# A change to a kernel

A Trainium2 kernel in raw Bass. Each change is traced through the code before it is run; then its result is given, and at the end why.

## The inputs

From the reference program:

~~~python
kernel_name = 'mk_conv_attn_hybrid_d2_conv_nchw768_r2_216f9c'
~~~

The reference program's inputs, by name, type and shape:

~~~text
x: float32 [8, 384, 32, 32]
L0_conv_proj_w: float32 [384, 384, 3, 3]
L0_conv_proj_b: float32 [384]
L0_conv_off_w: float32 [18, 384, 3, 3]
L0_conv_off_b: float32 [18]
L0_conv_mask_w: float32 [9, 384, 3, 3]
L0_conv_mask_b: float32 [9]
L0_conv_gamma: float32 [384]
L0_conv_beta: float32 [384]
L1_attn_w_qkv: float32 [384, 1152]
L1_attn_w_ln: float32 [384]
L1_attn_w_proj: float32 [384, 384]
L1_ffn_Wq: float32 [384, 384]
L1_ffn_bq: float32 [384]
L1_ffn_Wk: float32 [384, 384]
L1_ffn_bk: float32 [384]
L1_ffn_Wv: float32 [384, 384]
L1_ffn_bv: float32 [384]
L1_ffn_Wr: float32 [384, 12]
L1_ffn_br: float32 [12]
L1_ffn_Wo: float32 [384, 384]
L1_ffn_bo: float32 [384]
L1_ffn_ln_g: float32 [384]
L1_ffn_ln_b: float32 [384]
~~~

## The kernel

This version passes the check below. Parts that the changes do not touch are left out, as marked.

~~~python
from contextlib import ExitStack
import numpy as np
import concourse.bass as bass
from concourse import mybir
from concourse.alu_op_type import AluOpType as ALU
ACT = mybir.ActivationFunctionType
AX = mybir.AxisListType
F32 = mybir.dt.float32
BF16 = mybir.dt.bfloat16
U32 = mybir.dt.uint32
P = 128
BATCH, C, SIDE = 8, 384, 32
PIX = SIDE * SIDE
CH = C // P
TAPS = 9
TILES = PIX // P
BLOCKS = BATCH * TILES
GROUP = 4
GROUPS = BLOCKS // GROUP
# ... lines 20 to 24 left out
LEAD = SIDE + 1
IMG_ROWS = PIX + LEAD
HEADS, HD = 12, 32
KEPT = 6
ROUND = float(3 * 2 ** 22)
MASKED = -1e30
def shape_constants():
# ... lines 32 to 47 left out
    before = np.arange(HEADS)[None, :] < np.arange(HEADS)[:, None]
    quarter = np.arange(P)[:, None] % 32 == np.arange(3 * TAPS)[None, :]
    return {
# ... lines 51 to 53 left out
        "before": np.tile(before.astype(f), (P, 1, 1)),
        "rot_cos": np.tile(cos, (1, HEADS)).astype(f),
        "rot_sin": np.tile(sin, (1, HEADS)).astype(f),
        "causal": np.where(p[None, :] <= p[:, None], f(0), f(MASKED)).astype(f),
        "ident": np.eye(P, dtype=f),
# ... lines 59 to 62 left out
class Chain:
    def __init__(self, eng, sem, base):
        self.eng, self.sem, self.base, self.n = eng, sem, base, 0
    def step(self, ins, apart=False):
        self.n += 1
        ins.then_inc(self.sem, 1)
        self.eng.wait_ge(self.sem, self.base + self.n)
        if apart:
            self.eng.nop(nofuse=True)
def build(nc, io):
    x_img = io["x"].rearrange("b (o p) h w -> b p o (h w)", p=P)
    out_img = io["out"].rearrange("b (o p) h w -> b p o (h w)", p=P)
    table = nc.dram_tensor("corner_table", (BATCH * IMG_ROWS, CORNERS * C), F32, kind="Internal").ap()
    tokens = nc.dram_tensor("tokens", (BLOCKS, P, C), F32, kind="Internal").ap()
    with ExitStack() as whole:
        def sem(name):
            return whole.enter_context(nc.semaphore(name))
        def sb(stack, name, shape, dt=F32):
            return stack.enter_context(nc.sbuf_tensor(name, [P] + shape, dt))
        def bank(stack, name, dt=F32, width=512):
            return stack.enter_context(nc.psum_tensor(name, [P, width], dt))
        ident = sb(whole, "ident", [P])
        neg_half = sb(whole, "neg_half", [BLOCKS])
        token_stats = sb(whole, "token_stats", [BLOCKS, 2])
        token_rstd = sb(whole, "token_rstd", [BLOCKS])
        with ExitStack() as layers:
            y = sb(layers, "y", [BLOCKS, CH, P])
            conv_stats = sb(layers, "conv_stats", [CH, GROUPS, 6])
            with ExitStack() as conv:
                tap_index = nc.dram_tensor("tap_index", (GROUPS, P, TAPS * GROUP), U32, kind="Internal").ap()
                corner_w = nc.dram_tensor("corner_w", (GROUPS, P, CORNERS * TAPS * GROUP), F32, kind="Internal").ap()
                w_conv = sb(conv, "b_w", [TAPS, CH, C])
                b_conv = sb(conv, "b_b", [CH])
                conv_consts = sem("conv_consts")
                offsets_and_table(nc, io, sem, sb, bank, x_img, table, ident, tap_index, corner_w, neg_half, y, w_conv,
# ... lines 98 to 105 stand in the diff
    NOUT = 3 * TAPS
    QUARTER = 32
    HALF = PIX // 2
    with ExitStack() as mem:
        x_in = [sb(mem, f"a_x{u}", [CH, PIX]) for u in range(2)]
        size = CH * PADW * PADW
        y_flat = y[:].rearrange("p n o q -> p (n o q)")
        xpad = [y_flat[:, u * size:(u + 1) * size].rearrange("p (o h w) -> p o h w", o=CH, h=PADW)
                for u in range(2)]
# ... lines 115 to 129 left out
        shift = sb(mem, "a_shift", [CH])
# ... lines 131 to 139 left out
        place = [sb(mem, f"a_place{u}", [2, TAPS, GROUP], U32) for u in range(2)]
        corner = [sb(mem, f"a_corner{u}", [2, CORNERS, TAPS, GROUP]) for u in range(2)]
        row = sb(mem, "a_row", [TILES, TAPS])
        gps = bank(mem, "a_gps")
        cps = [bank(mem, f"a_cps{f}") for f in range(2)]
        offps = [bank(mem, f"a_offps{u}") for u in range(2)]
        tps = [bank(mem, f"a_tps{u}") for u in range(2)]
        consts = sem("a_consts")
        cleared = sem("a_cleared")
        x_loaded = [sem(f"a_x_loaded{u}") for u in range(2)]
# ... lines 150 to 171 left out
        with nc.Block() as block:
            @block.sync
            def _(sp):
                def load_x(j, u, first=False):
                    if not first:
                        sp.wait_ge(tp_ready, TILES * (2 * j + u - 1))
                        sp.wait_ge(padded, 2 * j + u - 1)
                    sp.dma_start(x_in[u][:], x_img[2 * j + u]).then_inc(x_loaded[u], 16)
                load_x(0, 0, first=True)
                sp.dma_start(same_group[:], io["same_group"]).then_inc(consts, 16)
                sp.dma_start(ident[:], io["ident"]).then_inc(consts, 16)
                sp.dma_start(w_off[:], io["w_off"]).then_inc(consts, 16)
                sp.dma_start(b_off[:], io["b_off"]).then_inc(consts, 16)
                sp.dma_start(add_quarters[:], io["add_quarters"]).then_inc(consts, 16)
                sp.dma_start(tap_pos[:], io["tap_pos"]).then_inc(consts, 16)
                sp.dma_start(table_row0[:], io["table_row0"]).then_inc(consts, 16)
                load_x(0, 1, first=True)
                sp.wait_ge(cleared, 4)
                for s, d in enumerate(CORNER_SHIFT):
                    for first, many in ((0, LEAD - d), (LEAD - d + PIX, d)):
                        if many:
                            sp.dma_start(img_rows[first:first + many, :, s * C:(s + 1) * C],
                                         tok[0][0:many]).then_inc(gaps_filled, 16)
                sp.dma_start(w_conv[:], io["w_conv"]).then_inc(conv_consts, 16)
                sp.dma_start(b_conv[:], io["b_conv"]).then_inc(conv_consts, 16)
# ... lines 197 to 204 left out
                def turn(j, u, more):
                    if more:
                        load_x(j + 1, u)
                    sp.wait_ge(tp_free, TILES * (2 * j + u + 1) + 2)
                    for s, d in enumerate(CORNER_SHIFT):
                        first = (2 * j + u) * IMG_ROWS + LEAD - d
                        dst = table[bass.ds(first, PIX), s * C:(s + 1) * C].rearrange("(t p) c -> p t c", p=P)
                        sp.dma_start(dst, tok[u]).then_inc(table_written[u], 16)
# ... lines 213 to 229 left out
            def _(pool):
                nc.gpsimd.memset(tok[0], 0.0).then_inc(cleared, 1)
                nc.gpsimd.memset(neg_half[:], -0.5).then_inc(cleared, 1)
# ... lines 233 to 235 left out
                def turn(j, u):
                    n = 2 * j + u
                    pool.wait_ge(var_ready, n + 1)
                    nc.gpsimd.tensor_tensor(rstd[:], gvar[:], neg_half[:, 0:CH], ALU.pow).then_inc(rstd_ready, 1)
                    pool.wait_ge(xn_ready, n + 1)
                    pool.nop(nofuse=True)
                    for o in range(CH):
                        last = nc.gpsimd.tensor_copy(xpad[u][:, o, 1:1 + SIDE, 1:1 + SIDE],
                                                     x_in[u][:, o].rearrange("p (h w) -> p h w", w=SIDE))
                    last.then_inc(padded, 1)
# ... lines 246 to 249 left out
            def _(dve):
                for u in range(2):
                    dve.sem_inc(table_written[u], 1)
                    dve.sem_inc(places_written[u], 1)
                dve.sem_inc(tp_free, 2)
                dve.wait_ge(consts, 16 * NCONST)
                def statistics(j, u):
                    n = 2 * j + u
                    c = Chain(dve, fchain, 7 * n)
                    dve.wait_ge(x_loaded[u], 16 * (j + 1))
# ... lines 260 to 268 left out
                    nc.vector.tensor_tensor(stat[:, :, 1], stat[:, :, 1], mv[:, :, 1], ALU.add).then_inc(stats_ready, 1)
                    assert c.n == 3
                def norm(j, u):
# ... lines 272 to 278 left out
                    nc.vector.tensor_scalar(gvar[:], gvar[:], 1e-5, None, ALU.add).then_inc(var_ready, 1)
# ... lines 280 to 284 left out
                def places(j, u):
# ... lines 286 to 291 left out
                    dve.sem_inc(raw_ready, 1)
# ... lines 293 to 339 left out
            def _(act):
                def normalise(j, u):
                    n = 2 * j + u
                    act.wait_ge(norm_ready, n + 1)
                    for o in range(CH):
                        last = nc.scalar.activation(x_in[u][:, o], x_in[u][:, o], ACT.Identity,
                                                    bias=norm_shift[u][:, o:o + 1], scale=norm_scale[u][:, o:o + 1])
                    last.then_inc(xn_ready, 1)
                def tokens_out(j, u):
                    n = 2 * j + u
                    act.wait_ge(table_written[u], 16 * CORNERS * j + 1)
                    for i in range(TILES):
                        act.wait_ge(tp_ready, TILES * n + i + 1)
                        nc.scalar.activation(tok[u][:, i], tps[i % 2][:, 0:C], ACT.Copy).then_inc(tp_free, 1)
                def conv_out(n):
                    for f in range(2):
                        act.wait_ge(conv_psum, 2 * n + f + 1)
                        nc.scalar.activation(part[f][:], cps[f][:], ACT.Copy).then_inc(part_ready, 1)
# ... lines 358 to 379 left out
            def _(pe):
                pe.wait_ge(consts, 16 * NCONST)
# ... lines 382 to 416 left out
                def turn(j, u, following=None):
                    n = 2 * j + u
                    conv(n, u, 0)
                    if following is not None:
                        front(n + 1)
                    conv(n, u, 1)
                    if following is not None:
                        turn_tokens(*following)
                    offsets(n, u)
# ... lines 426 to 432 left out
def deform_conv(nc, io, sem, sb, bank, table, ident, tap_index, corner_w, y, conv_stats, w_conv, b_conv, conv_consts):
# ... lines 434 to 438 left out
    with ExitStack() as mem:
# ... lines 440 to 444 left out
        tps = [bank(mem, f"b_tps{u}") for u in range(2)]
# ... lines 446 to 452 left out
        tps_free = sem("b_tps_free")
# ... lines 454 to 458 left out
        with nc.Block() as block:
            @block.sync
            def _(sp):
# ... lines 462 to 476 left out
            def _(pool):
# ... lines 478 to 490 left out
            def _(dve):
                dve.sem_inc(transposed, MIXES)
                dve.sem_inc(tps_free, 2)
                dve.sem_inc(sampled_free, 2)
                dve.sem_inc(acc_free, 2)
                dve.sem_inc(mixed, SLOTS)
                dve.wait_ge(conv_consts, 32)
                def take(n, g, is_last=False):
# ... lines 499 to 506 left out
                    dve.sem_inc(acc_free, 1)
# ... lines 508 to 510 left out
                def turn(n, first=False, is_last=False):
                    for t in range(TURN):
                        s, i = divmod(t, GROUP)
                        g, k = divmod(s, TAPS)
                        if t % (TURN // 2) == 0:
                            dve.wait_ge(places_loaded[g], 32 * (n + 1))
                        if k == 2 and i == 0:
                            if g == 1:
                                take(n, 0)
                            elif not first:
                                take(n - 1, 1)
                        c = Chain(dve, chain, 2 * (TURN * n + t))
                        dve.wait_ge(begun, TURN * n + t + 1)
                        src, dst = got[t % SLOTS], mix[t % MIXES]
                        for q in range(1, CORNERS):
                            ins = nc.vector.scalar_tensor_tensor(dst[:], src[:, q * C:(q + 1) * C],
                                                                 weight[g][:, q, k, i:i + 1], dst[:], ALU.mult,
                                                                 ALU.add)
                            if q < CORNERS - 1:
                                c.step(ins)
                        ins.then_inc(mixed, 1)
                turn(0, first=True)
                with dve.Fori(1, BATCH - 1) as n:
# ... lines 534 to 537 left out
            def _(act):
                def begin(n, t):
                    g, k, i = t // (TURN // 2), t // GROUP % TAPS, t % GROUP
# ... lines 541 to 544 left out
                    nc.scalar.activation(mix[t % MIXES][:], got[t % SLOTS][:, 0:C], ACT.Copy,
                                         scale=weight[g][:, 0, k, i:i + 1]).then_inc(begun, 1)
                def evacuate(n, t):
                    s, i = divmod(t, GROUP)
# ... lines 549 to 551 left out
                    nc.scalar.activation(sampled[s % 2][:, :, i * P:(i + 1) * P],
                                         tps[t % 2][:, 0:C].rearrange("p (o q) -> p o q", q=P),
                                         ACT.Copy).then_inc(evacuated, 1)
                    act.wait_ge(evacuated, TURN * n + t + 1)
                    act.sem_inc(tps_free, 1)
                def turn(n, is_last=False):
                    for t in range(TURN):
                        if t + AHEAD < TURN:
                            begin(n, t + AHEAD)
                        elif not is_last:
                            begin(n + 1, t + AHEAD - TURN)
                        evacuate(n, t)
                for t in range(AHEAD):
                    begin(0, t)
                with act.Fori(0, BATCH - 1) as n:
# ... lines 567 to 569 left out
            def _(pe):
                pe.wait_ge(conv_consts, 32)
                def product(n, s, i):
                    g, k = divmod(s, TAPS)
                    if i == 0:
                        if k == 0:
                            pe.wait_ge(acc_free, 2 * n + g + 1)
                        pe.wait_ge(evacuated, GROUP * (STEPS * n + s + 1))
                    pairs = [(co, ci) for co in range(CH) for ci in range(CH)]
                    for co, ci in pairs[i * CH * CH // GROUP:(i + 1) * CH * CH // GROUP]:
# ... lines 580 to 582 left out
                    if i == GROUP - 1:
                        if k == TAPS - 1:
                            last.then_inc(acc_ready, 1)
                            pe.wait_ge(acc_ready, 2 * n + g + 1)
                            pe.sem_inc(sampled_free, 1)
                        else:
                            last.then_inc(sampled_free, 1)
                def turn(n, first=False):
                    for s in range(STEPS):
                        for i in range(GROUP):
                            t = s * GROUP + i
                            pe.wait_ge(mixed, TURN * n + t + SLOTS + 1)
                            pe.wait_ge(tps_free, TURN * n + t + 1)
                            for o in range(CH):
                                last = nc.tensor.transpose(tps[t % 2][:, o * P:(o + 1) * P],
                                                           mix[t % MIXES][:, o * P:(o + 1) * P], ident[:])
                            last.then_inc(transposed, 1)
                            if s:
                                product(n, s - 1, i)
                            elif not first:
                                product(n - 1, STEPS - 1, i)
                turn(0, first=True)
                with pe.Fori(1, BATCH) as n:
# ... lines 606 to 612 stand in the diff
        act_out = [sb(mem, f"c_act{u}", [CH, WIDE]) for u in range(2)]
        gamma = sb(mem, "c_gamma", [CH])
        beta = sb(mem, "c_beta", [CH])
        mv = sb(mem, "c_mv", [CH, 2])
        var = sb(mem, "c_var", [CH])
        rstd = sb(mem, "c_rstd", [CH])
        scale = sb(mem, "c_scale", [CH])
        shift = sb(mem, "c_shift", [CH])
        tst = sb(mem, "c_tst", [GROUP, 6])
        tmv = sb(mem, "c_tmv", [GROUP, 2])
        tvar = sb(mem, "c_tvar", [BLOCKS])
# ... lines 624 to 666 stand in the diff
                    last = nc.vector.bn_aggr(mv[:, o], conv_stats[:, o])
                c.step(last)
                nc.vector.tensor_scalar(var[:], mv[:, :, 1], 1e-5, None, ALU.add).then_inc(var_ready, 1)
                dve.wait_ge(rstd_ready, 1)
# ... lines 671 to 729 stand in the diff
        w_low = sb(mem, "d_w_low", [CH, 3 * C], F32R)
        h_high = sb(mem, "d_h_high", [CH, P], F32R)
        h_low = sb(mem, "d_h_low", [CH, P], F32R)
        v = [sb(mem, f"d_v{u}", [C]) for u in range(2)]
        square = sb(mem, "d_square", [2, C])
        ssq = sb(mem, "d_ssq", [2])
        ms = sb(mem, "d_ms", [2])
        rqk = sb(mem, "d_rqk", [2])
        part_a = sb(mem, "d_part_a", [2, C])
# ... lines 739 to 743 left out
        neg_top = sb(mem, "d_neg_top", [HEADS])
        prob = sb(mem, "d_prob", [HEADS, P])
        psum = sb(mem, "d_psum", [HEADS])
        prob_t = sb(mem, "d_prob_t", [HEADS, P])
        inv = sb(mem, "d_inv", [HEADS])
        mixed = sb(mem, "d_mixed", [C])
        mixed_t = sb(mem, "d_mixed_t", [CH, P])
        tst = sb(mem, "d_tst", [6])
        tmv = sb(mem, "d_tmv", [1, 2])
# ... lines 753 to 759 stand in the diff
        ht_psum = sem("d_ht_psum")
        ht_high = sem("d_ht_high")
        ht_ready = sem("d_ht_ready")
        qk_psum = sem("d_qk_psum")
        v_psum = sem("d_v_psum")
        squared = sem("d_squared")
        v_ready = sem("d_v_ready")
        ms_ready = sem("d_ms_ready")
        rqk_ready = sem("d_rqk_ready")
# ... lines 769 to 788 left out
        token_var = sem("d_token_var")
        token_done = sem("d_token_done")
# ... lines 791 to 793 left out
        ORDER = HALVES[0] + HALVES[1]
        def turns(eng, turn):
            turn(0, 0, False, 2)
            with eng.Fori(0, (BLOCKS - 4) // 2) as j:
                turn(2 * j + 1, 1, True, 2)
                turn(2 * j + 2, 0, True, 2)
            turn(END - 2, 1, True, 2)
            turn(END - 1, 0, True, 1)
            turn(END, 1, True, 0)
# ... lines 803 to 814 stand in the diff
                sp.wait_ge(stored, 16 * BLOCKS)
            @block.gpsimd
            def _(pool):
                pool.wait_ge(consts, 16 * CONSTS)
                nc.gpsimd.tensor_tensor(rot_a[:], rot_a[:], w_ln[:, 0], ALU.mult).then_inc(tables, 1)
                nc.gpsimd.tensor_tensor(rot_b[:], rot_b[:], w_ln[:, 1], ALU.mult).then_inc(tables, 1)
                nc.gpsimd.tensor_copy(ident_lo[:], ident[:]).then_inc(tables, 1)
                for c in range(CH):
                    nc.gpsimd.tensor_copy(causal_lo[:, c], causal[:]).then_inc(tables, 1)
                with pool.Fori(0, BLOCKS) as n:
                    pool.wait_ge(ms_ready, n + 1)
                    nc.gpsimd.tensor_tensor(rqk[:], ms[:], neg_half[:, 0:2], ALU.pow).then_inc(rqk_ready, 1)
                    for w in range(2):
                        pool.wait_ge(parts, 2 * n + w + 1)
                        nc.gpsimd.tensor_tensor(qk[:, w], part_a[:, w], part_b[:, w], ALU.add).then_inc(rotated, 1)
                pool.wait_ge(token_var, 1)
                nc.gpsimd.tensor_tensor(token_rstd[:], tvar[:], neg_half[:], ALU.pow).then_inc(token_done, 1)
            @block.vector
            def _(dve):
                dve.sem_inc(qkt_ready, 2)
                dve.sem_inc(mt_ready, 2)
                dve.sem_inc(out_done, 1)
                dve.wait_ge(tables, 3 + CH)
                def norm(n):
                    blk = bass.ds(n, 1)
                    if not isinstance(n, int) or n:
                        dve.wait_ge(ht_psum, n)
                    nc.vector.tensor_scalar(h[:], y[:, blk].rearrange("p n o q -> p (n o q)"),
                                            token_stats[:, blk, 0], token_rstd[:, blk], ALU.subtract,
# ... lines 844 to 848 left out
                def rotate(n):
                    dve.wait_ge(squared, n + 1)
                    nc.vector.tensor_scalar(ms[:], ssq[:], 1.0 / C, 1e-6, ALU.mult, ALU.add).then_inc(ms_ready, 1)
                    dve.wait_ge(rqk_ready, n + 1)
                    half = "p (h s d) -> p h s d"
                    for w, src in enumerate((b_q, b_k)):
                        nc.vector.scalar_tensor_tensor(part_a[:, w], src[:, 0:C], rqk[:, w:w + 1], rot_a[:],
# ... lines 856 to 858 left out
                        b4 = rot_b[:].rearrange(half, s=2, d=HD // 2)
# ... lines 860 to 889 left out
                def add(n):
                    blk = bass.ds(n, 1)
                    dve.wait_ge(out_psum, n + 1)
                    tok = y[:, blk].rearrange("p n o q -> p (n o q)")
                    nc.vector.tensor_tensor(tok, tok, b_v[:, 0:C], ALU.add).then_inc(bchain, 1)
                    dve.wait_ge(bchain, n + 1)
                    dve.sem_inc(out_done, 1)
                def statistics(n):
                    blk = bass.ds(n, 1)
                    tok = y[:, blk].rearrange("p n o q -> p (n o q)")
                    c = Chain(dve, fchain, 3 * n)
                    c.step(nc.vector.bn_stats(tst[:], tok), apart=True)
                    c.step(nc.vector.bn_aggr(tmv[:, 0], tst[:]))
                    c.step(nc.vector.tensor_copy(token_stats[:, blk], tmv[:]))
                def turn(i, u, project, later):
                    if later == 2:
                        low(i + 2)
                    inverse(i)
                    if project:
                        add(i - 1)
                    divide(i)
                    if project:
                        statistics(i - 1)
                    if later:
                        maxima(i + 1)
                    if later == 2 and (not isinstance(i, int) or i + 3 < BLOCKS):
                        norm(i + 3)
                    if later == 2:
                        rotate(i + 2)
                norm(0)
                dve.wait_ge(w_split, CH)
                for o in range(CH):
                    nc.vector.tensor_tensor(w_low[:, o], w_qkv[:, o], w_high[:, o], ALU.subtract).then_inc(w_split, 1)
# ... lines 923 to 932 left out
                nc.vector.tensor_scalar(tvar[:], token_stats[:, :, 1], 1e-5, None, ALU.add).then_inc(token_var, 1)
            @block.scalar
            def _(act):
                def three(out, src):
                    return nc.scalar.activation(out, src[:, 0:C].rearrange("p (o q) -> p o q", q=P), ACT.Copy)
                def copy_prob(n):
                    act.wait_ge(pt_psum, n + 1)
                    for q in range(CH):
                        nc.scalar.activation(prob_t[:, 4 * q:4 * q + 4], b_s[q][:].rearrange("p (h k) -> p h k", k=P),
                                             ACT.Copy).then_inc(pt_ready, 1)
# ... lines 943 to 952 left out
                def exponentials(n):
                    for half, heads in enumerate(HALVES):
                        act.wait_ge(top_ready, 2 * n + half + 1)
                        for head in heads:
                            c, r = divmod(head, 4)
                            last = nc.scalar.activation(prob[:, head], b_s[r][:, c * P:(c + 1) * P], ACT.Exp,
                                                        bias=neg_top[:, head:head + 1], scale=SCALE,
# ... lines 960 to 966 left out
                def copy_v(n, u):
                    act.wait_ge(v_psum, n + 1)
                    nc.scalar.activation(v[u][:], b_v[:, 0:C], ACT.Copy).then_inc(v_ready, 1)
                def turn(i, u, project, later):
                    if later == 2:
                        copy_h(i + 2)
                    copy_prob(i)
                    if later:
                        copy_qk(i + 1)
                    copy_mixed(i)
                    if later:
                        exponentials(i + 1)
                    if later == 2:
                        squares(i + 2)
                        copy_v(i + 2, u)
                act.wait_ge(consts, 16 * CONSTS)
                for o in range(CH):
                    nc.scalar.activation(w_high[:, o], w_qkv[:, o], ACT.Copy).then_inc(w_split, 1)
# ... lines 985 to 994 left out
            def _(pe):
# ... lines 996 to 1056 left out
                def turn(i, u, before, later):
                    if later == 2:
                        turn_h(i + 2)
                    turn_prob(i)
                    if before:
                        project(i - 1, i + 1 if later else END)
                    mix(i, u)
                    if later:
                        turn_qk(i + 1, last=(later == 1))
                    if not before:
                        pe.wait_ge(v_ready, 2)
                    turn_mixed(i)
                    if later:
                        scores(i + 1)
                    if later == 2:
                        make_qkv(i + 2)
# ... lines 1073 to 1082 left out
def head_attention(nc, io, sem, sb, bank, out_img, tokens, ident, neg_half, token_stats, token_rstd):
    WIDE = KEPT * HD
    SIDES = 2
    LOT = WIDE // SIDES
    SCALE = 1.0 / float(np.sqrt(np.float32(HD)))
    HALF = PIX // 2
    STEPS = TILES
    LAST = BATCH - 1
# ... lines 1091 to 1098 left out
    BQK_AT = W_COLS + HD
    ROW = W_COLS + HD + 1
    RING = 4
# ... lines 1102 to 1125 left out
    FIRST = ([("wt", i) for i in range(9)] + [("bvt", 0)] + [("h", t) for t in range(TILES)] + [("logit", 0), ("x", 0)]
# ... lines 1127 to 1156 left out
    with ExitStack() as mem:
# ... lines 1158 to 1165 left out
        before = sb(mem, "e_before", [HEADS, HEADS])
# ... lines 1167 to 1210 left out
        tst = sb(mem, "e_tst", [6])
        tmv = [sb(mem, f"e_tmv{i}", [2]) for i in range(RING)]
# ... lines 1213 to 1219 left out
        consts = sem("e_consts")
# ... lines 1221 to 1281 left out
        with nc.Block() as block:
            @block.sync
            def _(sp):
                def load_image(n):
                    sp.dma_start(tok[:], img_tokens[n]).then_inc(tok_loaded, 16)
                def load_heads(n, u):
                    sp.wait_ge(heads_picked, n + 1)
                    sp.nop(nofuse=True)
                    for s in range(KEPT):
                        at = sp.value_load(head_at[0:1, s:s + 1], min_val=0, max_val=HEADS - 1)
                        sp.dma_start(w_kept[u][:, s:s + 1], w_all[:, bass.ds(at, 1)]).then_inc(w_loaded, 16)
                def load_output_rows(n, u, used=None):
# ... lines 1294 to 1297 left out
                    for s in range(KEPT):
                        at = sp.value_load(head_at[0:1, s:s + 1], min_val=0, max_val=HEADS - 1)
                        sp.dma_start(wo_kept[u][HD * (s % 3):HD * (s % 3 + 1), s // 3],
                                     wo_rows[bass.ds(at * HD, HD), :]).then_inc(wo_loaded, 16)
# ... lines 1302 to 1334 left out
                def turn(n, u, tail=True, prep=True, load=True):
                    count = Fills(n, ordered(tail, prep))
                    for s in range(KEPT):
                        if s + 2 < KEPT or prep:
                            to, _, slot = owner(n, u, s + 2)
                            stack_up(to, slot)
                        if tail and s >= 2:
                            store(n - 1, 2 * s - 4)
                        if prep and s == 2:
                            load_heads(n + 1, 1 - u)
                        if tail and s >= 2:
                            store(n - 1, 2 * s - 3)
                        if s + 1 < KEPT or prep:
                            to, _, slot = owner(n, u, s + 1)
                            place_row(to, slot)
                        if s == KEPT - 1:
                            load_tail(n)
                            if prep:
                                load_output_rows(n + 1, 1 - u, count.of(("out", TILES - 1)) if tail else None)
                        if load and s == 2:
                            sp.wait_ge(h_ready, TILES * (n + 2))
                            sp.nop(nofuse=True)
                            load_image(n + 2)
                first = Fills(None, FIRST)
                load_image(0)
                sp.dma_start(wo_rows.rearrange("(o p) c -> p o c", p=P), io["w_o"]).then_inc(wo_loaded, 16)
                for dst, name in ((w_t, "w_t"), (w_r, "w_r"), (b_r, "b_r"), (b_vt, "b_v"), (rows, "rows"),
                                  (slot_ids, "slot_ids"), (head_ids, "head_ids"), (before, "before")):
                    sp.dma_start(dst[:], io[name]).then_inc(consts, 16)
                for q in range(4):
                    sp.dma_start(b_quarters[HD * q:HD * (q + 1)],
                                 io["b_qk"].rearrange("(i d) o w -> d i o w", d=HD)).then_inc(consts, 16)
# ... lines 1367 to 1369 left out
                sp.wait_ge(z_free, first.of(("bvt", 0)) + 1)
# ... lines 1371 to 1388 left out
            def _(pool):
# ... lines 1390 to 1397 left out
                def normalise(n, t, z_of):
# ... lines 1399 to 1403 left out
                    nc.gpsimd.tensor_scalar(h[t % 2][:], tok[:, t], img_rstd[:, t:t + 1], img_shift[:, t:t + 1],
                                            ALU.mult, ALU.add).then_inc(h_ready, 1)
                def residual(n, k):
# ... lines 1407 to 1412 left out
                    nc.gpsimd.tensor_scalar(hb[i][:], t_tok[:, k], t_rstd[:, k:k + 1], t_shift[:, k:k + 1],
                                            ALU.mult, ALU.add).then_inc(residual_made, 1)
                    pool.wait_ge(residual_made, TILES * n + k + 1)
                    nc.gpsimd.tensor_tensor(hb[i][:], hb[i][:], rows[:, 0], ALU.add).then_inc(hb_ready, 1)
                def root(n, k):
                    pool.wait_ge(zvar_ready, TILES * n + k + 1)
                    nc.gpsimd.tensor_tensor(zrstd[k % RING][:], zvar[k % RING][:], neg_half[:, 0:1], ALU.pow).then_inc(
                        zrstd_ready, 1)
# ... lines 1421 to 1441 left out
                def turn(n, u, tail=True, prep=True):
                    count = Fills(n, ordered(tail, prep))
                    if prep:
                        statistics(n + 1, img_stats, img_mean, img_rstd, img_shift)
                    if tail:
                        statistics(n - 1, t_stats, t_mean, t_rstd, t_shift)
                    for s in range(KEPT):
                        for c in range(STEPS):
                            if prep:
                                for t in range(TILES):
                                    if H_STEPS[t] == (s, c):
                                        normalise(n + 1, t, count.of(("h", t - 2)) if t >= 2 else None)
                            if tail and residual_of(s, c) is not None:
                                residual(n - 1, residual_of(s, c))
                            if tail and 1 <= s <= 4 and c in (3, 5):
                                root(n - 1, 2 * (s - 1) + c // 5)
                                finish(n - 1, 2 * (s - 1) + c // 5)
                            if prep and (s, c) == (2, 4):
                                scale_heads(n + 1, 1 - u)
# ... lines 1461 to 1464 left out
                first = Fills(None, FIRST)
# ... lines 1466 to 1478 left out
            def _(dve):
# ... lines 1480 to 1621 left out
                def turn(n, u, tail=True, prep=True):
                    count = Fills(n, ordered(tail, prep))
                    for s in range(KEPT):
                        for c in range(STEPS):
                            if c == 5 and (s + 1 < KEPT or prep):
                                to, _, slot = owner(n, u, s + 1)
# ... lines 1628 to 1649 left out
                first = Fills(None, FIRST)
# ... lines 1651 to 1674 left out
            def _(act):
# ... lines 1676 to 1692 left out
                def high_part(n, s, u, z_of):
# ... lines 1694 to 1699 left out
                    nc.scalar.activation(high[:], b_z[:], ACT.Identity,
                                         bias=w_kept[u][:, s, BQK_AT:BQK_AT + 1]).then_inc(high_ready, 1)
# ... lines 1702 to 1724 left out
                def turn(n, u, tail=True, prep=True):
                    count = Fills(n, ordered(tail, prep))
                    for s in range(KEPT):
                        for c in range(STEPS):
                            at = next_tile(n, s, c, prep, LEAD_TILES - 1)
                            if at is not None:
                                sums(*at)
                            if c == 1 and (s or tail):
                                odd_copy(*((n, s - 1) if s else (n - 1, KEPT - 1)))
                            if c == 0 and (s + 2 < KEPT or prep):
                                to, side, slot = owner(n, u, s + 2)
                                high_part(to, slot, side, count.of(("x", s + 2)))
                            if c == 4 and (s + 1 < KEPT or prep):
                                to, _, slot = owner(n, u, s + 1)
                                logarithm(to, slot)
                            exponentials(n, s, c)
                act.wait_ge(consts, 16 * CONSTS)
                first = Fills(None, FIRST)
# ... lines 1743 to 1755 left out
            def _(pe):
# ... lines 1757 to 1854 left out
                def turn(n, u, tail=True, prep=True):
                    count = Fills(n, ordered(tail, prep))
                    for s in range(KEPT):
                        for c in range(STEPS):
                            at = next_tile(n, s, c, prep)
                            if at is not None:
                                next_scores(*at)
                            scores(n, s, c)
                            if c == 0 and s:
                                mix(n, s - 1, u, PAIRS - 1)
                            elif c == 0 and tail:
                                mix(n - 1, KEPT - 1, 1 - u, PAIRS - 1)
                            elif c % 2 == 0 and c:
                                mix(n, s, u, c // 2 - 1)
                            if c == 6 and (s + 3 < KEPT or prep):
                                to, side, slot = owner(n, u, s + 3)
                                begin_x(to, side, slot, count.of(("x", s + 3)))
                            for f in fills(s, c, tail, prep):
                                if f[0] in ("out", "turned"):
                                    fill(n - 1, 1 - u, f, count.of(f))
                                elif f[0] in ("x", "row"):
                                    to, side, slot = owner(n, u, f[1])
                                    fill(to, side, (f[0], slot), count.of(f), begun=(f[0] == "x"))
                                else:
                                    fill(n + 1, 1 - u, f, count.of(f))
                first = Fills(None, FIRST)
# ... lines 1881 to 1892 left out
def kernel(**inputs):
# ... lines 1894 to 1919 left out
    arrays["w_ln"] = _np.tile(_np.stack([ln[order], ln[partner]]), (P, 1, 1))
# ... lines 1921 to 1929 left out
    io, fed = {}, {}
    for name, v in arrays.items():
        v = _np.ascontiguousarray(v)
        fed["in_" + name] = v
        io[name] = nc.dram_tensor("in_" + name, v.shape, _mybir.dt.from_np(v.dtype), kind="ExternalInput").ap()
    io["out"] = nc.dram_tensor("out_0", (BATCH, C, SIDE, SIDE), F32, kind="ExternalOutput").ap()
# ... lines 1936 to 1938 left out
~~~

## The check

Each version is built for the chip and then run in the instruction-level simulator with its race detector on. The run must end, and the outputs must be finite and agree with the reference within bounds. A version can fail by a data race, a semaphore race, a deadlock, NaN or inf, wrong values, a read of memory that it has not written, or a refusal by the build. The simulator fills memory that was never written with NaN and refuses most reads of bytes that still belong to an earlier tile.

## Change 1, to the kernel above

~~~diff
--- before.py
+++ after.py
@@ -98,8 +98,20 @@
                                   b_conv, conv_consts)
                 deform_conv(nc, io, sem, sb, bank, table, ident, tap_index, corner_w, y, conv_stats, w_conv, b_conv,
                             conv_consts)
-            batch_norm_gelu(nc, io, sem, sb, bank, x_img, ident, neg_half, y, conv_stats, token_stats, token_rstd)
-            block_attention(nc, io, sem, sb, bank, ident, neg_half, y, tokens, token_stats, token_rstd)
+            with ExitStack() as blocks:
+                w_qkv = sb(blocks, "d_w_qkv", [CH, 3 * C])
+                w_proj = sb(blocks, "d_w_proj", [CH, C])
+                rot_a = sb(blocks, "d_rot_a", [C])
+                rot_b = sb(blocks, "d_rot_b", [C])
+                w_ln = sb(blocks, "d_w_ln", [2, C])
+                causal = sb(blocks, "d_causal", [P])
+                block_consts = ((w_qkv, "w_qkv"), (w_proj, "w_proj"), (rot_a, "rot_cos"), (rot_b, "rot_sin"),
+                                (w_ln, "w_ln"), (causal, "causal"))
+                consts = sem("d_consts")
+                batch_norm_gelu(nc, io, sem, sb, bank, x_img, ident, neg_half, y, conv_stats, token_stats, token_rstd,
+                                block_consts, consts)
+                block_attention(nc, io, sem, sb, bank, ident, neg_half, y, tokens, token_stats, token_rstd,
+                                [tile for tile, _ in block_consts], consts)
         head_attention(nc, io, sem, sb, bank, out_img, tokens, ident, neg_half, token_stats, token_rstd)
 def offsets_and_table(nc, io, sem, sb, bank, x_img, table, ident, tap_index, corner_w, neg_half, y, w_conv, b_conv,
                       conv_consts):
@@ -606,7 +618,8 @@
                     turn(n)
                 for i in range(GROUP):
                     product(BATCH - 1, STEPS - 1, i)
-def batch_norm_gelu(nc, io, sem, sb, bank, x_img, ident, neg_half, y, conv_stats, token_stats, token_rstd):
+def batch_norm_gelu(nc, io, sem, sb, bank, x_img, ident, neg_half, y, conv_stats, token_stats, token_rstd,
+                    block_consts, block_loaded):
     WIDE = GROUP * P
     with ExitStack() as mem:
         x_in = [sb(mem, f"c_x{u}", [CH, WIDE]) for u in range(2)]
@@ -624,43 +637,86 @@
         tps = [bank(mem, f"c_tps{i}") for i in range(2 * GROUP)]
         consts = sem("c_consts")
         x_loaded = [sem(f"c_x_loaded{u}") for u in range(2)]
-        x_free = sem("c_x_free")
         var_ready = sem("c_var_ready")
         rstd_ready = sem("c_rstd_ready")
         coef_ready = sem("c_coef_ready")
         act_ready = sem("c_act_ready")
         summed = sem("c_summed")
         transposed = sem("c_transposed")
-        tps_free = sem("c_tps_free")
+        measured = sem("c_measured")
+        copied = sem("c_copied")
         chain = sem("c_chain")
         lchain = sem("c_lchain")
         token_var = sem("c_token_var")
         token_done = sem("c_token_done")
+        LAST = BATCH - 1
+        def halves(eng, turn):
+            for u in range(2):
+                turn(0, u, True)
+            with eng.Fori(1, BATCH) as n:
+                for u in range(2):
+                    turn(n, u, False)
         with nc.Block() as block:
             @block.sync
             def _(sp):
+                def turn(n, u, first):
+                    if not first:
+                        sp.wait_ge(transposed, GROUP * (2 * n + u - 1))
+                    sp.dma_start(x_in[u][:], x_img[n, :, :, u * WIDE:(u + 1) * WIDE]).then_inc(x_loaded[u], 16)
                 sp.dma_start(gamma[:], io["gamma"]).then_inc(consts, 16)
                 sp.dma_start(beta[:], io["beta"]).then_inc(consts, 16)
-                with sp.Fori(0, BATCH) as n:
+                for u in range(2):
+                    turn(0, u, True)
+                for tile, name in block_consts:
+                    sp.dma_start(tile[:], io[name]).then_inc(block_loaded, 16)
+                with sp.Fori(1, BATCH) as n:
                     for u in range(2):
-                        sp.wait_ge(x_free, 2 * n + u + 1)
-                        sp.dma_start(x_in[u][:], x_img[n, :, :, u * WIDE:(u + 1) * WIDE]).then_inc(x_loaded[u], 16)
+                        turn(n, u, False)
             @block.gpsimd
             def _(pool):
+                def root(n, u):
+                    group = bass.ds(TILES * n + GROUP * u, GROUP)
+                    pool.wait_ge(token_var, 2 * n + u + 1)
+                    nc.gpsimd.tensor_tensor(token_rstd[:, group], tvar[:, group], neg_half[:, 0:GROUP],
+                                            ALU.pow).then_inc(token_done, 1)
+                def turn(n, u, first):
+                    pool.wait_ge(act_ready, 2 * n + u + 1)
+                    pool.wait_ge(x_loaded[u], 16 * (n + 1))
+                    nc.gpsimd.tensor_tensor(x_in[u][:], x_in[u][:], act_out[u][:], ALU.add).then_inc(summed, 1)
+                    if not first:
+                        root(n - 1, u)
                 pool.wait_ge(var_ready, 1)
                 nc.gpsimd.tensor_tensor(rstd[:], var[:], neg_half[:, 0:CH], ALU.pow).then_inc(rstd_ready, 1)
-                with pool.Fori(0, BATCH) as n:
-                    for u in range(2):
-                        pool.wait_ge(act_ready, 2 * n + u + 1)
-                        pool.wait_ge(x_loaded[u], 16 * (n + 1))
-                        nc.gpsimd.tensor_tensor(x_in[u][:], x_in[u][:], act_out[u][:], ALU.add).then_inc(summed, 1)
-                pool.wait_ge(token_var, 1)
-                nc.gpsimd.tensor_tensor(token_rstd[:], tvar[:], neg_half[:], ALU.pow).then_inc(token_done, 1)
+                halves(pool, turn)
+                for u in range(2):
+                    root(LAST, u)
             @block.vector
             def _(dve):
-                dve.sem_inc(x_free, 2)
+                def turn(n, u, first):
+                    c = Chain(dve, lchain, 3 * (2 * n + u))
+                    for i in range(GROUP // 2, GROUP):
+                        count = TILES * n + u * GROUP + i
+                        dve.wait_ge(transposed, count + 1)
+                        tile = tps[u * GROUP + i][:, 0:C]
+                        nc.vector.tensor_copy(y[:, bass.ds(count, 1)].rearrange("p n o q -> p (n o q)"), tile)
+                        last = nc.vector.bn_stats(tst[:, i], tile)
+                    c.step(last)
+                    dve.sem_inc(measured, 1)
+                    dve.wait_ge(copied, 2 * n + u + 3)
+                    dve.nop(nofuse=True)
+                    for i in range(GROUP // 2):
+                        tile = y[:, bass.ds(TILES * n + u * GROUP + i, 1)].rearrange("p n o q -> p (n o q)")
+                        last = nc.vector.bn_stats(tst[:, i], tile)
+                    c.step(last, apart=True)
+                    for i in range(GROUP):
+                        last = nc.vector.bn_aggr(tmv[:, i], tst[:, i])
+                    c.step(last)
+                    group = bass.ds(TILES * n + u * GROUP, GROUP)
+                    nc.vector.tensor_copy(token_stats[:, group], tmv[:])
+                    nc.vector.tensor_scalar(tvar[:, group], tmv[:, :, 1], 1e-5, None, ALU.add).then_inc(token_var, 1)
                 dve.sem_inc(summed, 2)
-                dve.sem_inc(tps_free, 2 * GROUP)
+                dve.sem_inc(measured, 2)
+                dve.sem_inc(copied, 2)
                 dve.wait_ge(consts, 32)
                 c = Chain(dve, chain, 0)
                 for o in range(CH):
@@ -671,59 +727,54 @@
                 c.step(nc.vector.tensor_tensor(scale[:], rstd[:], gamma[:], ALU.mult))
                 c.step(nc.vector.tensor_tensor(shift[:], mv[:, :, 0], scale[:], ALU.mult))
                 nc.vector.tensor_tensor(shift[:], beta[:], shift[:], ALU.subtract).then_inc(coef_ready, 1)
-                with dve.Fori(0, BATCH) as n:
-                    for u in range(2):
-                        c = Chain(dve, lchain, 3 * (2 * n + u))
-                        for i in range(GROUP):
-                            count = TILES * n + u * GROUP + i
-                            dve.wait_ge(transposed, count + 1)
-                            tile = tps[u * GROUP + i][:, 0:C]
-                            nc.vector.tensor_copy(y[:, bass.ds(count, 1)].rearrange("p n o q -> p (n o q)"), tile)
-                            last = nc.vector.bn_stats(tst[:, i], tile)
-                        c.step(last, apart=True)
-                        dve.sem_inc(tps_free, GROUP)
-                        dve.sem_inc(x_free, 1)
-                        for i in range(GROUP):
-                            last = nc.vector.bn_aggr(tmv[:, i], tst[:, i])
-                        c.step(last)
-                        c.step(nc.vector.tensor_copy(token_stats[:, bass.ds(TILES * n + u * GROUP, GROUP)], tmv[:]))
-                nc.vector.tensor_scalar(tvar[:], token_stats[:, :, 1], 1e-5, None, ALU.add).then_inc(token_var, 1)
+                halves(dve, turn)
             @block.scalar
             def _(act):
+                def gelu(n, u):
+                    act.wait_ge(summed, 2 * n + u + 1)
+                    act.nop(nofuse=True)
+                    for o in range(CH):
+                        last = nc.scalar.activation(
+                            act_out[u][:, o].rearrange("p (b q) -> p b q", q=P),
+                            y[:, bass.ds(TILES * n + u * GROUP, GROUP), o], ACT.Gelu,
+                            bias=shift[:, o:o + 1], scale=scale[:, o:o + 1])
+                    last.then_inc(act_ready, 1)
+                def copies(n, u):
+                    for i in range(GROUP // 2):
+                        count = TILES * n + u * GROUP + i
+                        act.wait_ge(transposed, count + 1)
+                        act.nop(nofuse=True)
+                        last = nc.scalar.activation(y[:, bass.ds(count, 1)].rearrange("p n o q -> p (n o q)"),
+                                                    tps[u * GROUP + i][:, 0:C], ACT.Copy)
+                    last.then_inc(copied, 1)
                 act.wait_ge(coef_ready, 1)
-                with act.Fori(0, BATCH) as n:
-                    for u in range(2):
-                        act.wait_ge(summed, 2 * n + u + 1)
-                        act.nop(nofuse=True)
-                        for o in range(CH):
-                            last = nc.scalar.activation(
-                                act_out[u][:, o].rearrange("p (b q) -> p b q", q=P),
-                                y[:, bass.ds(TILES * n + u * GROUP, GROUP), o], ACT.Gelu,
-                                bias=shift[:, o:o + 1], scale=scale[:, o:o + 1])
-                        last.then_inc(act_ready, 1)
+                gelu(0, 0)
+                gelu(0, 1)
+                copies(0, 0)
+                with act.Fori(1, BATCH) as n:
+                    gelu(n, 0)
+                    copies(n - 1, 1)
+                    gelu(n, 1)
+                    copies(n, 0)
+                copies(LAST, 1)
             @block.tensor
             def _(pe):
-                with pe.Fori(0, BATCH) as n:
-                    for u in range(2):
-                        pe.wait_ge(summed, 2 * n + u + 3)
-                        for i in range(GROUP):
-                            count = TILES * n + u * GROUP + i
-                            pe.wait_ge(tps_free, count + 1)
-                            for o in range(CH):
-                                last = nc.tensor.transpose(tps[u * GROUP + i][:, o * P:(o + 1) * P],
-                                                           x_in[u][:, o, i * P:(i + 1) * P], ident[:])
-                            last.then_inc(transposed, 1)
-def block_attention(nc, io, sem, sb, bank, ident, neg_half, y, tokens, token_stats, token_rstd):
+                def turn(n, u, first):
+                    pe.wait_ge(summed, 2 * n + u + 3)
+                    pe.wait_ge(measured, 2 * n + u + 1)
+                    pe.wait_ge(copied, 2 * n + u + 1)
+                    for i in range(GROUP):
+                        for o in range(CH):
+                            last = nc.tensor.transpose(tps[u * GROUP + i][:, o * P:(o + 1) * P],
+                                                       x_in[u][:, o, i * P:(i + 1) * P], ident[:])
+                        last.then_inc(transposed, 1)
+                halves(pe, turn)
+def block_attention(nc, io, sem, sb, bank, ident, neg_half, y, tokens, token_stats, token_rstd, block_consts, consts):
     F32R = mybir.dt.float32r
     SCALE = 1.0 / float(np.sqrt(np.float32(HD)))
     with ExitStack() as mem:
-        w_qkv = sb(mem, "d_w_qkv", [CH, 3 * C])
-        w_proj = sb(mem, "d_w_proj", [CH, C])
-        rot_a = sb(mem, "d_rot_a", [C])
-        rot_b = sb(mem, "d_rot_b", [C])
-        w_ln = sb(mem, "d_w_ln", [2, C])
+        w_qkv, w_proj, rot_a, rot_b, w_ln, causal = block_consts
         ident_lo = sb(mem, "d_ident_lo", [P], BF16)
-        causal = sb(mem, "d_causal", [P])
         causal_lo = sb(mem, "d_causal_lo", [CH, P], BF16)
         h = sb(mem, "d_h", [C])
         w_high = sb(mem, "d_w_high", [CH, 3 * C], F32R)
@@ -753,7 +804,6 @@
         tvar = sb(mem, "d_tvar", [BLOCKS])
         b_ht, b_q, b_k, b_v = [bank(mem, f"d_front{i}") for i in range(4)]
         b_s = [bank(mem, f"d_back{i}") for i in range(4)]
-        consts = sem("d_consts")
         tables = sem("d_tables")
         w_split = sem("d_w_split")
         h_ready = sem("d_h_ready")
@@ -803,12 +853,6 @@
         with nc.Block() as block:
             @block.sync
             def _(sp):
-                sp.dma_start(w_qkv[:], io["w_qkv"]).then_inc(consts, 16)
-                sp.dma_start(w_proj[:], io["w_proj"]).then_inc(consts, 16)
-                sp.dma_start(rot_a[:], io["rot_cos"]).then_inc(consts, 16)
-                sp.dma_start(rot_b[:], io["rot_sin"]).then_inc(consts, 16)
-                sp.dma_start(w_ln[:], io["w_ln"]).then_inc(consts, 16)
-                sp.dma_start(causal[:], io["causal"]).then_inc(consts, 16)
                 with sp.Fori(0, BLOCKS) as n:
                     sp.wait_ge(out_done, n + 2)
                     sp.dma_start(tokens[n], y[:, bass.ds(n, 1)].rearrange("p n o q -> p (n o q)")).then_inc(stored, 16)
~~~

### Trace

1. Diff, in order.
 - `build`: six attention constants go to an outer stack `blocks`, and `d_consts` moves with them. Both functions gain arguments.
 - Batch-norm semaphores: `c_x_free` and `c_tps_free` go, `c_measured` and `c_copied` come. `LAST` and `halves` are new.
 - sync: loads gated by `transposed`. Six constant loads follow the first two image halves.
 - gpsimd: `root` computes `token_rstd` four columns at a time.
 - vector: evacuates banks i=2,3, measures tiles 0,1 from `y`, writes `tvar` per group.
 - scalar: `gelu` and `copies`, interleaved; `copies` evacuates banks i=0,1.
 - tensor: waits on `summed`, `measured`, `copied`.
 - `block_attention`: unpacks the six tiles and loses its allocations, its semaphore and its six DMAs.

2. Do the moved allocations fit, and are they alive at each read? Whole-kernel tiles take 512+256+512+256 = 1536 bytes, `y` takes 64·384·4 = 98304 and `conv_stats` 1152. The constants add 13824+4608+3072+3072+512 = 25088. `x_in` and `act_out` add 24576, plus small tiles. About 151 KB stands against roughly 208 KiB. The attention stage holds the same set as before. `with ExitStack() as blocks` encloses both calls, so the constants outlive the first block.

3. Who writes the constants before they are read? `sp.dma_start(tile[:], io[name]).then_inc(block_loaded, 16)` runs six times, giving 96 on the same `consts` object. Attention engines still execute `pool.wait_ge(consts, 16 * CONSTS)` and the scalar counterpart; the definition of `CONSTS` is not printed, but the number of loads is unchanged at six. The names pair as before: `rot_a` with `rot_cos`, `rot_b` with `rot_sin`. The overlaid convolution bytes were last used in an earlier Block, and `w_conv` already crosses a Block in the same manner under `conv_consts`.

4. Input slots. sync at (1,0) waits `transposed` ≥ 4·(2+0-1) = 4, at (1,1) 8, at (7,1) 4·14 = 56. The value 4 means all transposes of (0,0) finished reading `x_in[0]`; 56 covers (6,1). Those transposes follow `summed`, which follows gpsimd's in-place add, which follows the previous `x_loaded`. Only one load per `x_loaded[u]` is therefore in flight, and gpsimd's `16 * (n + 1)` is unambiguous.

5. `act_out` reuse. `gelu(1,0)` waits `summed` ≥ 3 = seed 2 plus gpsimd (0,0). `gelu(7,1)` waits 16 = 2 plus 14 adds, the last being (6,1). That is the previous reader of side 1.

6. PSUM reuse. PE at (0,0) waits 1 and at (0,1) waits 2, covered by the seeds. At (1,0) both `measured` and `copied` must be 3: seed 2 plus turn (0,0). At (7,1) both must be 16: 2 plus 14 turns, the last (6,1). `measured` is raised after `c.step(last)`, whose awaited instruction is the last bank reader on a strict FIFO engine. `copied` sits on the last ScalarE copy, likewise FIFO. Is a bank read by two engines at once? ScalarE reads `tps[4u+0..1]`, VectorE reads `tps[4u+2..3]`, and the new VectorE statistics for i=0,1 read `y`. The reader sets are disjoint, and PE is held by both waits.

7. Can `copied`, with two incrementers, be met by the wrong one? ScalarE's first increment needs `transposed` ≥ 1, which needs PE to have seen `copied` ≥ 1, and only `dve.sem_inc(copied, 2)` can supply that. So the seed always precedes. `summed` is also safe: ScalarE starts after `coef_ready`, which VectorE raises after seeding. `measured`, `transposed` and `token_var` each have one incrementing engine.

8. `y` hazards. Both evacuators write tiles of (n,u) after `transposed` for that tile; the path gelu read → `act_ready` → add → `summed` → transpose → `transposed` orders the earlier read. VectorE then reads tiles 0,1 after `dve.wait_ge(copied, 2 * n + u + 3)`: turn (0,0) waits 3 and (7,1) waits 18 = 2+16. That value requires that very turn's ScalarE copy. Read after write closes.

9. VectorE chain. Per turn there are three steps: last bank statistics, last `y` statistics, last aggregate; base `3 * (2n+u)` matches, ending at 48. All `tst` writes complete before `bn_aggr`: i=2,3 are covered by step 1, i=0,1 by step 2. `tmv` is complete at step 3 before the copy and the `tensor_scalar`. The copy to `token_stats` lost its own wait. Does the next turn's `bn_aggr` overwrite `tmv` too early? Two awaited steps of later FIFO instructions intervene, so both readers are finished. `tvar` no longer reads `token_stats` but `tmv`, so no unguarded same-engine read after write is introduced.

10. `root`. In turn (1,0), gpsimd waits `token_var` ≥ 1 for group (0,0), columns 0..3; in (7,1) it waits 14 for (6,1); the trailing roots wait 15 and 16. Columns run 0..63 without a gap, final group `ds(60,4)`. Shapes are [128,4] for out, `tvar` and `neg_half[:, 0:4]`, all SBUF, fitting GpSimd. VectorE's `tmv[:, :, 1]` is also [128,4]. `token_var` is attached after the `token_stats` copy on VectorE, so the final wait at 16 covers that copy as well before the Block ends.

11. Does the ScalarE order lock up? Start: gelu(0,0), gelu(0,1), copies(0,0) waits `transposed` 1 and 2; PE (0,0) needs `summed` 3, supplied by gpsimd after gelu(0,0). Iteration n=1: gelu(1,0) needs `summed` 3; copies(0,1) needs `transposed` 5,6 from PE (0,1), which needs gpsimd (0,1); gelu(1,1) needs 4; copies(1,0) needs PE (1,0), hence gpsimd (1,0), whose add precedes its root. gpsimd (1,1) first passes root(0,0), which needs VectorE (0,0) and `copied` 3, already supplied.

12. Middle and last trips. At n=4, copies(4,0) needs gpsimd's add (4,0). Before it lies root(2,1), needing copies(2,1), issued in iteration 3. At n=7, gpsimd (7,1) add follows root(6,0), needing copies(6,0), issued at the end of iteration 6. Its own root(6,1) needs copies(6,1), issued after gelu(7,0), which needs only `summed` 15. copies(7,1) needs `transposed` 61,62. No cycle appears.

13. Removed waits. `x_free` demanded that the evacuation finish, but the input slot is released already when transposes complete, so `transposed` replaces it. `tps_free` is replaced by the pair in step 6. The final whole-width power is replaced by 16 groups. Values are unchanged apart from statistics reading the fp32 copy in SBUF instead of the same fp32 values in PSUM.

14. Weighing. No fault was found. The riskiest new access is VectorE's `bn_stats` on `y` tiles written by ScalarE; `dve.wait_ge(copied, 2 * n + u + 3)` closes it. The remaining doubt lies in register-offset operands for GpSimd's `pow`, on which the Trainium skill does not say anything adverse. The forecast is a pass.

Verdict before the run: it passes the check (chance of passing: 88 in 100).

### Result

The version passed the check. It also gave the right result on a Trainium2 chip.

## Why change 1 passed

A near version failed with a data race:

~~~text
PsumBankConflict: PSUM bank conflict (core 0): Activation READ(c_tps0) and the earlier DVE READ(c_tps0) both use PSUM bank 0, partitions 0-31, and nothing orders them: the earlier instruction is DVE instruction #2168 and engine Activation is only synchronized with DVE instructions through #2167.
Prior Instruction I-6856 : DVE BNStats wait:S[c_transposed]>=1 out=[dt.float32@c_tst_set:[[24, 128], [1, 6]]] in=[dt.float32@c_tps0_set:[[512, 128], [1, 384]]] 
Current Instruction I-7035 : ACT Activation out=[dt.float32@y_set:[[24576, 128], [1, 384]]] in=[dt.float32@c_tps0_set:[[512, 128], [1, 384]], 0, 1, 0] func=ActivationFunctionType.Copy 
~~~

From that version to this one:

~~~diff
--- before.py
+++ after.py
@@ -694,14 +694,19 @@
             def _(dve):
                 def turn(n, u, first):
-                    c = Chain(dve, lchain, 2 * (2 * n + u))
-                    for i in range(GROUP):
+                    c = Chain(dve, lchain, 3 * (2 * n + u))
+                    for i in range(GROUP // 2, GROUP):
                         count = TILES * n + u * GROUP + i
                         dve.wait_ge(transposed, count + 1)
                         tile = tps[u * GROUP + i][:, 0:C]
-                        if i >= GROUP // 2:
-                            nc.vector.tensor_copy(y[:, bass.ds(count, 1)].rearrange("p n o q -> p (n o q)"), tile)
+                        nc.vector.tensor_copy(y[:, bass.ds(count, 1)].rearrange("p n o q -> p (n o q)"), tile)
+                        last = nc.vector.bn_stats(tst[:, i], tile)
+                    c.step(last)
+                    dve.sem_inc(measured, 1)
+                    dve.wait_ge(copied, 2 * n + u + 3)
+                    dve.nop(nofuse=True)
+                    for i in range(GROUP // 2):
+                        tile = y[:, bass.ds(TILES * n + u * GROUP + i, 1)].rearrange("p n o q -> p (n o q)")
                         last = nc.vector.bn_stats(tst[:, i], tile)
                     c.step(last, apart=True)
-                    dve.sem_inc(measured, 1)
                     for i in range(GROUP):
                         last = nc.vector.bn_aggr(tmv[:, i], tst[:, i])
~~~

The place most likely to break is the split evacuation of the transpose banks between VectorE and ScalarE. After `transposed` reaches a tile's count, both engines are released together, and nothing orders one against the other.

The near version let VectorE loop over all of `range(GROUP)`, so `nc.vector.bn_stats(tst[:, i], tile)` read `c_tps0` while ScalarE's Copy read it too. The message names exactly that pair: I-6856, which waits only on `S[c_transposed]>=1`, and I-7035, both on PSUM bank 0, partitions 0-31. The Trainium skill's PSUM page states the rule: two engines may not access one bank and quadrant at the same time, and a ScalarE read against a VectorE read counts. The different `y` destination does not help.

In this version `for i in range(GROUP // 2, GROUP)` keeps VectorE's bank reads on tiles 2 and 3, and ScalarE's `copies` takes tiles 0 and 1. Statistics for tiles 0 and 1 now read `y`. That creates a cross-engine read after write, closed by `dve.wait_ge(copied, 2 * n + u + 3)`: at (0,0) the value 3 is the seed 2 plus that turn's own copy; at (7,1) it is 18, or 2 plus 16. Before reuse, PE waits on both `measured` and `copied`.

The trace in hindsight. The forecast was right. Step 6 decided it: it asked whether two engines read one bank and found disjoint reader sets, with the first two statistics taken from `y`. Step 8 closed the new read of `y` with the `copied` wait. Step 3 rested partly on a left-out line, the definition of `CONSTS`; the six loads printed before and after the move support it. The result settles step 14's doubt about register-offset operands for GpSimd's `pow`: the build took them, and the chip gave the right result.

To carry over. When PSUM evacuation is split between ScalarE and VectorE, list every read of each bank by engine, statistics included, because two unordered reads of one bank and quadrant already conflict. Where a read is moved to the SBUF copy instead, find the wait on the engine that writes that copy.
